# A change to a kernel

A Trainium2 kernel in Tile. Each change is traced through the code before it is run; then its result is given, and at the end why.

## The inputs

The reference program's inputs, by name, type and shape:

~~~text
L0_attn_x: float32 [8, 512, 128]
L0_attn_wq1: float32 [64, 64]
L0_attn_bq1: float32 [64]
L0_attn_wk1: float32 [64, 64]
L0_attn_bk1: float32 [64]
L0_attn_wv1: float32 [64, 64]
L0_attn_bv1: float32 [64]
L0_attn_wo1: float32 [64, 64]
L0_attn_bo1: float32 [64]
L0_attn_wq2: float32 [64, 64]
L0_attn_bq2: float32 [64]
L0_attn_wk2: float32 [64, 64]
L0_attn_bk2: float32 [64]
L0_attn_wv2: float32 [64, 64]
L0_attn_bv2: float32 [64]
L0_attn_wo2: float32 [64, 64]
L0_attn_bo2: float32 [64]
L0_attn_g1: float32 [64]
L0_attn_be1: float32 [64]
L0_attn_g2: float32 [64]
L0_attn_be2: float32 [64]
L0_attn_w_ff1: float32 [512, 128]
L0_attn_b_ff1: float32 [512]
L0_attn_w_ff2: float32 [128, 512]
L0_attn_b_ff2: float32 [128]
L0_attn_g_ff: float32 [128]
L0_attn_be_ff: float32 [128]
L0_ffn_Wg: float32 [128, 16]
L0_ffn_w1: float32 [16, 128, 512]
L0_ffn_w2: float32 [16, 512, 128]
L1_attn_Wq: float32 [128, 128]
L1_attn_Wk: float32 [128, 128]
L1_attn_Wv: float32 [128, 128]
L1_attn_Wo: float32 [128, 128]
L1_ffn_gate_w: float32 [8, 128]
L1_ffn_gate_b: float32 [8]
L1_ffn_w0: float32 [8, 256, 128]
L1_ffn_b0: float32 [8, 256]
L1_ffn_w1: float32 [8, 256, 128]
L1_ffn_b1: float32 [8, 256]
L1_ffn_w2: float32 [8, 128, 256]
L1_ffn_b2: float32 [8, 128]
~~~

## The kernel

This version passes the check below. Parts that the changes do not touch are left out, as marked.

~~~python
from contextlib import ExitStack, nullcontext
import ml_dtypes
import numpy as np
import concourse.bass as bass
import concourse.tile as tile
from concourse import mybir
from concourse.masks import make_identity
from concourse._compat import with_exitstack
F32 = mybir.dt.float32
BF16 = mybir.dt.bfloat16
I32 = mybir.dt.int32
AF = mybir.ActivationFunctionType
ALU = mybir.AluOpType
AX = mybir.AxisListType
PSUM = bass.MemoryType.PSUM
DRAM = bass.MemoryType.DRAM
P = 128
B, S, D = 8, 512, 128
T = B * S
NT = T // P
TB = S // P
DH = 64
DK = 8
NH = 16
EPS = 1e-5
DFF = 512
E0, F0 = 16, 512
CAP = T // E0
E1, H1 = 8, 256
NEG = -1.0e30
MAGIC = float(0x5F3759DF)
BLK = 256
NB = 2 * T // BLK + E1 - 1
RS = T + BLK
XW = D + 1
NSLOT = E1 * RS + E1 * BLK
# ... lines 37 to 43 stand in the diff
for _name, _n in _ROWS:
    _ROW_AT[_name] = (sum(n for _, n in _ROWS[: len(_ROW_AT)]), _n)
NROW = sum(n for _, n in _ROWS)
@with_exitstack
def recurrent_moe_kernel(ctx: ExitStack, tc: tile.TileContext, a: dict, out: bass.AP):
    nc = tc.nc
    pool = lambda name, bufs, **kw: ctx.enter_context(tc.tile_pool(name=name, bufs=bufs, **kw))
    const = pool("const", 1)
# ... lines 52 to 59 stand in the diff
        return p_pj.tile(shape, F32, tag="pj", name=name)
    def wt(shape, name, dt=F32, tag=None, bufs=2):
        return work.tile(shape, dt, tag=tag or name, name=name, bufs=bufs)
# ... lines 63 to 65 left out
    for b in range(B):
# ... lines 67 to 83 left out
    def row(name, n=TB):
        at, width = _ROW_AT[name]
# ... lines 86 to 93 left out
    wff2 = load("wff2", [P, DFF // P, D])
# ... lines 95 to 103 left out
    before = ct([P, P], "before")
# ... lines 105 to 117 left out
    xn = ct([P, NT, D], "xn")
    gw = ct([P, NT], "gw")
    gidx = ct([P, NT], "gidx", I32)
    w01 = ct([P, 2, NT], "w01")
    msb = [ct([P, 64], f"msb{i}") for i in range(2)]
    slots = dram.tile([2 * T, D], F32, name="slots")
# ... lines 124 to 127 left out
    def scattered(name, ins):
        tc.declare_no_dep(ins.ins, group=name, reason="distinct rows")
        tc.add_to_no_dep_group(name, ins.ins)
        scatters[name].append(ins.ins)
    def behind(name, ins):
        for i in scatters[name]:
# ... lines 134 to 171 stand in the diff
        w = wqkvo[layer]
        def inputs():
            if layer == 0:
                pt = transposes(z[:, tiles(b), :], "z")
                zT = wt([P, S], "zT")
                nc.scalar.copy(zT, pt)
            else:
                zT = z[:, tiles(b), :].rearrange("p n d -> p (n d)")
            zTs[s] = zT
            stks[s] = dram2.tile([2, NTERM, P, S], BF16, tag="stk", name="stk")
        def side(j):
            ps = bank([P, S], "pqk")
            nc.tensor.matmul(ps, w[:, j, :], zTs[s], start=True, stop=True)
            pc = wt([P, 3, S], "pc", BF16)
            r = wt([P, S], "r1")
# ... lines 187 to 201 stand in the diff
                else:
                    src = pc[:, 0:-n, :]
                nc.sync.dma_start(out=dst, in_=src)
        def stacks():
            for j in range(2):
                t = stk[s % 2][j]
                src = stks[s][j].rearrange("r (d h p) t -> h (r d) p t", d=DK, h=2)
                for h in range(2):
                    nc.sync.dma_start(out=t[64 * h : 64 * h + NTERM * DK], in_=src[h])
                    if b < 2:
# ... lines 212 to 217 stand in the diff
                nc.tensor.matmul(
                    pv[:, i].rearrange("p c t d -> p (c t d)"), zTs[s][:, i * P : (i + 1) * P], w[:, 2, :],
                    start=True, stop=True,
                )
            for c in range(2):
                dst = vbuf[s % 2][:, :, c, :, c * DK : (c + 1) * DK]
                if layer == 0:
                    bias = row("bv").rearrange("p i (c t d) -> p i c t d", c=2, t=8)[:, :, c]
                    nc.vector.tensor_tensor(dst, pv[:, :, c], bias, ALU.add)
                else:
# ... lines 228 to 240 stand in the diff
        nc.tensor.matmul(ps[:, 0:w], q[r, hp, qt * P : (qt + 1) * P], k[r, hp, 0:w], start=True, stop=True)
        col = 32 * u + t * 8 + c * 4 + qt
        dst = msb[s % 2][:, col : col + 1]
        if s < B:
            nc.vector.tensor_reduce(out=dst, in_=ps, axis=AX.X, op=ALU.max)
        else:
            junk = wt([P, S], "junk", BF16, bufs=1)
            nc.vector.tensor_tensor_reduce(
                out=junk[:, 0:w], in0=ps[:, 0:w], in1=dmask[:, S - w : S], scale=1.0, scalar=-3.0e38,
                op0=ALU.add, op1=ALU.max, accum_out=dst,
            )
    def flush(s, u):
        q = stk[s % 2][0]
# ... lines 254 to 264 stand in the diff
            nc.sync.dma_start(
# ... lines 266 to 281 stand in the diff
        nc.scalar.activation(et[:, t, 0:w], ps[:, 0:w], AF.Exp, scale=escale)
        if t == 3 and s >= B:
            nc.gpsimd.affine_select(
                out=et[:, :, 0:P], in_=et[:, :, 0:P], pattern=[[0, 4], [1, P]], compare_op=ALU.is_ge, fill=0.0,
# ... lines 286 to 291 stand in the diff
            avs[s, u] = p_av.tile([P, S], F32, tag="av", name="av")
        av = avs[s, u]
        et = ets.pop((s, u, kt, c))
        for t in range(4):
            nc.tensor.matmul(
                av[32 * t : 32 * t + 32, q0:S], vbuf[s % 2][:, kt, c, 4 * u + t, :], et[:, t, 0:w],
                start=(kt == 0 and c == 0), stop=(kt == TB - 1 and c == 1),
            )
    ots = {}
    def gathered(s, u):
        ot = wt([P, S], "ot")
        nc.scalar.copy(ot, avs.pop((s, u)))
        ots[s, u] = ot
    def outputs(s, u):
        ot = ots.pop((s, u))
        po = bank([P, TB, 4, 32], "po")
        for i in range(TB):
            nc.tensor.transpose(po[:, i].rearrange("p t e -> p (t e)"), ot[:, i * P : (i + 1) * P], ident)
        rc = wt([P, TB, 4, 2], "rc")
        nc.vector.reciprocal(rc, po[:, :, :, 16:18])
        if u == 0:
            ons[s] = wt([P, TB, D], "on")
        on = ons[s]
        for c in range(2):
            dst = on[:, :, 64 * u : 64 * u + 64].rearrange("p i (t c d) -> p i t c d", t=4, c=2)[:, :, :, c]
            nc.vector.tensor_tensor(
                dst, po[:, :, :, c * DK : (c + 1) * DK],
                rc[:, :, :, c : c + 1].to_broadcast([P, TB, 4, DK]), ALU.mult,
            )
# ... lines 321 to 327 stand in the diff
        onT = onTs.pop(s)
        pr = bank([P, TB, D], "pr")
        for i in range(TB):
            nc.tensor.matmul(
                pr[:, i, :], onT[:, i * P : (i + 1) * P], wqkvo[s // B][:, 3, :], start=True, stop=True
            )
        return pr
    def tail_a(b):
        st = {}
        yb = z[:, tiles(b), :]
# ... lines 338 to 355 stand in the diff
            st["yT"] = wt([P, S], "yT", bufs=1)
            nc.scalar.copy(st["yT"], pt)
            st["hT"] = wt([P, TB, S], "hTf", bufs=1)
            nc.gpsimd.tensor_add(yb, yb, row("bff2"))
        def hidden(c):
            ph = bank([P, S], "ph_f")
# ... lines 362 to 390 stand in the diff
    nc.gpsimd.iota(
        rev1, pattern=[[0, TB], [-1, E1]], base=E1, channel_multiplier=0, allow_small_or_imprecise_dtypes=True
    )
    base1 = ct([P, TB, E1], "base1")
    nc.gpsimd.iota(
        base1, pattern=[[0, TB], [RS, E1]], base=0, channel_multiplier=0, allow_small_or_imprecise_dtypes=True
    )
    def tail_b(b):
# ... lines 399 to 404 stand in the diff
                nc.gpsimd.indirect_dma_start(
# ... lines 406 to 411 stand in the diff
            th = wt([P, TB, D], "th", bufs=1)
            for i in range(TB):
                nc.scalar.activation(th[:, i, :], gm[:, i, :], AF.Tanh, scale=gw[:, b * TB + i : b * TB + i + 1])
            st["th"] = th
# ... lines 416 to 449 stand in the diff
            for n in range(2):
                oh = hot[:, n]
# ... lines 452 to 486 stand in the diff
            nc.vector.tensor_copy(gi, go)
            st["gi"] = gi
        def send(n):
            for i in range(TB):
                k = n * TB + i
                scattered("slots1", nc.gpsimd.indirect_dma_start(
# ... lines 493 to 500 stand in the diff
            st["w1"] = wt([P, F0], "w1", tag="w1")
            nc.sync.dma_start(out=st["w1"], in_=a["w1"][e])
            st["w2"] = wt([P, F0 // P, D], "w2", tag="w2")
            nc.sync.dma_start(out=st["w2"], in_=a["w2"][e].rearrange("(c p) m -> p c m", p=P))
            st["xe"] = wt([P, CAP // P, D], "xe", tag="xe")
            behind("slots", nc.sync.dma_start(
                out=st["xe"], in_=slots[e * CAP : (e + 1) * CAP, :].rearrange("(n p) d -> p n d", p=P)
            ))
        def turned():
            pt = bank([P, CAP], "pt_xe")
            for i in range(CAP // P):
                nc.tensor.transpose(pt[:, i * P : (i + 1) * P], st["xe"][:, i, :], ident)
            st["xeT"] = wt([P, CAP], "xeT", tag="xeT")
            nc.vector.tensor_copy(st["xeT"], pt)
            st["hT"] = wt([P, F0 // P, CAP], "heT", tag="heT", bufs=1)
        def hidden(c):
            ph = bank([P, 2, CAP], "ph_e")
            for i in range(2):
                nc.tensor.matmul(
                    ph[:, i, :], st["w1"][:, (c + i) * P : (c + i + 1) * P], st["xeT"], start=True, stop=True
# ... lines 521 to 540 stand in the diff
    )
    def in_turn():
        return tc.issue_after(tab["last"].ins) if "last" in tab else nullcontext()
    def table():
        f = lambda shape, name: wt(shape, name, tag=f"tb_{name}", bufs=1)
        steps = T // BLK
        thr = f([P, E1, steps], "thr")
        nc.gpsimd.iota(
            thr, pattern=[[0, E1], [BLK, steps]], base=0, channel_multiplier=0, allow_small_or_imprecise_dtypes=True
        )
        nc.vector.tensor_tensor(thr, run1.unsqueeze(2).to_broadcast([P, E1, steps]), thr, ALU.is_gt)
        nblk = f([P, E1], "nblk")
        nc.vector.tensor_reduce(out=nblk, in_=thr, axis=AX.X, op=ALU.add)
# ... lines 554 to 567 left out
        done = f([P, NB], "done")
# ... lines 569 to 582 left out
    def block(i):
        st = {}
        def loads():
# ... lines 586 to 597 left out
        def turned():
            pt = bank([P, BLK], "pt_xb")
            for n in range(2):
                nc.tensor.transpose(pt[:, n * P : (n + 1) * P], st["x"][:, n, 0:D], ident)
            st["xT"] = wt([P, BLK], "xbT", tag="xeT")
            nc.scalar.copy(st["xT"], pt)
# ... lines 604 to 606 left out
        def hidden(c):
            w = st["w"]
            ph = bank([P, 2, BLK], "ph_b")
            for j in (1, 0):
                nc.tensor.matmul(
                    ph[:, j, :], w[:, j * H1 + c * P : j * H1 + (c + 1) * P], st["xT"], start=True, stop=True
                )
            b0 = w[:, 3 * H1 + c : 3 * H1 + c + 1]
            b1 = w[:, 3 * H1 + 2 + c : 3 * H1 + 3 + c]
            both = wt([P, 2, BLK], "thb", tag="w2")
# ... lines 617 to 622 stand in the diff
            w2 = st["w"][:, 2 * H1 : 3 * H1].rearrange("p (c d) -> p c d", c=2)
            po = bank([P, 2, D], "po_b")
            for n in range(2):
                for c in range(2):
                    nc.tensor.matmul(
                        po[:, n, :], st["act"][:, c, n * P : (n + 1) * P], w2[:, c, :], start=(c == 0), stop=(c == 1)
                    )
            ob = wt([P, 2, D], "ob", tag="eo")
            b2 = st["w"][:, 3 * H1 + 4 :].unsqueeze(1).to_broadcast([P, 2, D])
            nc.vector.scalar_tensor_tensor(ob, po, 0.5, b2, ALU.mult, ALU.add)
            st["ob"] = ob
        def scatter():
            ob = st["ob"]
            for n in range(2):
                scattered("acc1", nc.gpsimd.indirect_dma_start(
                    out=acc1,
# ... lines 639 to 648 stand in the diff
            g = xn[:, 8 * (b % 2) : 8 * (b % 2) + 8, :].rearrange("p (m n) d -> p m n d", m=2)
            for n in range(2):
                r0 = n * T + b * S
                behind("acc1", nc.sync.dma_start(
                    out=g[:, n], in_=acc1[r0 : r0 + S, :].rearrange("(n p) d -> p n d", p=P)
                ))
# ... lines 655 to 663 stand in the diff
            nc.scalar.activation(g[:, 1], g[:, 0], AF.Tanh, scale=0.5)
        def close():
# ... lines 666 to 685 stand in the diff
            for j in range(i + 1):
                w = holt[:, i * P : (i + 1) * P] if j == 0 else holt[:, S + (i - j) * P : S + (i - j + 1) * P]
                nc.tensor.matmul(
                    ph[:, i], w, xv[:, b : b + 2, j, 0:DH], start=(j == 0), stop=(j == i)
                )
        for k in range(2):
            nc.scalar.copy(z[:, tiles(b + k), DH:D], ph[:, :, k, :])
    zero = wt([P, F0 // P, CAP], "zero", tag="heT", bufs=1).rearrange("p a b -> p (a b)")
    nc.gpsimd.memset(zero, 0.0)
    for i in range(T // (8 * P)):
# ... lines 696 to 702 stand in the diff
    incl = rt[1][:, 0].rearrange("p (e k) j -> p e (k j)", e=E0)
    def wide(t):
        return t.unsqueeze(2).to_broadcast([P, NT, E0])
    def route_consts():
        nc.gpsimd.memset(runs, 1.0)
        nc.gpsimd.memset(runs[:, :, 0:1], 0.0)
# ... lines 709 to 718 stand in the diff
        nc.scalar.copy(lg[:, tiles(b), :], pl)
    small = {n: ct([P, NT], f"rt_{n}") for n in ("top", "gate", "first", "loc", "valid", "base", "go", "spare")}
    sidx = ct([P, NT], "sidx", I32)
    def route0():
        top, gate, first, loc, valid, base, go, spare = small.values()
# ... lines 724 to 727 left out
        nc.vector.tensor_tensor(sh, lg, wide(top), ALU.subtract)
        nc.scalar.activation(sh, sh, AF.Exp)
        nc.vector.tensor_tensor(oh, lg, wide(top), ALU.is_equal)
        nc.vector.tensor_mul(oh, oh, rev)
        nc.vector.tensor_reduce(out=first, in_=oh, axis=AX.X, op=ALU.max)
        nc.vector.tensor_tensor(oh, oh, wide(first), ALU.is_equal)
# ... lines 734 to 743 left out
        nc.tensor.matmul(pin, before, oh, start=True, stop=True)
        nc.vector.tensor_tensor(sh, pin, incl.rearrange("p e j -> p j e"), ALU.add)
        nc.vector.tensor_mul(sh, sh, oh)
        nc.vector.tensor_reduce(out=loc, in_=sh, axis=AX.X, op=ALU.add)
        nc.vector.tensor_single_scalar(valid, loc, float(CAP), ALU.is_lt)
        nc.vector.scalar_tensor_tensor(gw, gate, 0.5, valid, ALU.mult, ALU.mult)
        nc.vector.tensor_scalar(base, first, -float(CAP), float(E0 * CAP), ALU.mult, ALU.add)
        nc.vector.tensor_add(go, base, loc)
# ... lines 752 to 755 left out
        nc.vector.tensor_single_scalar(loc, loc, float(CAP - 1), ALU.min)
        nc.vector.tensor_add(loc, loc, base)
        nc.vector.tensor_copy(gidx, loc)
    def dispatch0(b):
        for j in range(b * TB, (b + 1) * TB):
            scattered("slots", nc.gpsimd.indirect_dma_start(
# ... lines 762 to 858 stand in the diff
    level = np.zeros(S)
# ... lines 860 to 870 left out
def _extra_rows():
# ... lines 872 to 876 left out
    for h in range(NH):
        half, hp = divmod(h, 8)
        slope = float(np.float32(base ** (h + 1)))
        rest = slope / scale * np.arange(S)
        for i in range(3):
            part = rest.astype(bf)
# ... lines 883 to 898 left out
def _laid_out(z):
    def both(k):
# ... lines 901 to 919 left out
    w2 = z["L1_ffn_w2"].reshape(E1, D, H1 // P, P).transpose(0, 3, 2, 1).reshape(E1, P, H1)
# ... lines 921 to 956 left out
~~~

## The check

Each version is built for the chip and then run in the instruction-level simulator with its race detector on. The run must end, and the outputs must be finite and agree with the reference within bounds. A version can fail by a data race, a semaphore race, a deadlock, NaN or inf, wrong values, a read of memory that it has not written, or a refusal by the build. The simulator fills memory that was never written with NaN and refuses most reads of bytes that still belong to an earlier tile. Tile gives a tile its slot at its first write; tiles of one tag take their slots in the order in which the code first writes them, while other ready work may be reordered; a deadlock over slots is found when the kernel is built.

## Change 1, to the kernel above

~~~diff
--- before.py
+++ after.py
@@ -37,7 +37,8 @@
 PK = 3 * H1 + 4 + D
 NTERM = 6
 KSC = 61
-LEAD = 11
+LEAD = 12
+LAG = 2
 NQUAD = 16 * 16
 _ROWS = [("bv", D), ("bo", D), ("g12", D), ("be12", D), ("bff2", D), ("gff", D), ("beff", D), ("gate_b", E1)]
 _ROW_AT = {}
@@ -52,8 +53,8 @@
     work = pool("work", 2)
     dram = pool("dram", 1, space=DRAM)
     dram2 = pool("dram2", 2, space=DRAM)
-    p_s1 = pool("p_s1", 3, space=PSUM)
-    p_s2 = pool("p_s2", 2, space=PSUM)
+    p_s1 = pool("p_s1", 2, space=PSUM)
+    p_s2 = pool("p_s2", 3, space=PSUM)
     p_av = pool("p_av", 1, space=PSUM)
     p_pj = pool("p_pj", 2, space=PSUM)
     def bank(shape, name):
@@ -134,38 +135,74 @@
             tc.add_manual_dep(
                 ins.ins, i.name, mybir.DependencyInfo(mybir.DependencyClass.Sync, mybir.DependencyReason.DATA)
             )
+    first_e, last_e = 10.0, 82.0
+    first_b, last_b = 16 * B + 40.0, 248.0
     def tiles(b):
         return slice(b * TB, (b + 1) * TB)
-    def rstd_of(var, n, tag):
-        v = wt([P, n], f"nv_{tag}", bufs=2)
-        nc.vector.tensor_scalar_add(v, var, EPS)
-        h = wt([P, n], f"nh_{tag}", I32, bufs=2)
-        nc.vector.tensor_single_scalar(h, v.bitcast(I32), 1, ALU.arith_shift_right)
-        y = wt([P, n], f"ny_{tag}", bufs=2)
-        nc.vector.tensor_scalar(y.bitcast(I32), h, -1.0, MAGIC, ALU.mult, ALU.add)
-        t = wt([P, n], f"nt_{tag}", bufs=2)
+    def stats_of(srcs, name, into):
+        n = len(srcs)
+        mv = wt([P, n, 2], f"mv_{name}", bufs=4)
+        for k, src in enumerate(srcs):
+            st = wt([P, 6], "bnst", bufs=4)
+            nc.vector.bn_stats(st, src)
+            nc.vector.bn_aggr(mv[:, k, :], st)
+            if k % 2 and k + 1 < n:
+                yield
+        v, y, t = (wt([P, n], f"n{c}_{name}", bufs=4 if c == "y" else 2) for c in "vyt")
+        nc.gpsimd.tensor_scalar_add(v, mv[:, :, 1], EPS)
+        nc.gpsimd.tensor_scalar(y.bitcast(I32), v.bitcast(I32), -0.5, MAGIC, ALU.mult, ALU.add)
         for _ in range(3):
-            nc.vector.tensor_mul(t, y, y)
-            nc.vector.scalar_tensor_tensor(t, t, -0.5, v, ALU.mult, ALU.mult)
-            nc.vector.scalar_tensor_tensor(y, t, 1.5, y, ALU.add, ALU.mult)
-        return y
-    def stats_of(src, mv):
-        st = wt([P, 6], "bnst", bufs=4)
-        nc.vector.bn_stats(st, src)
-        nc.vector.bn_aggr(mv, st)
-    def normalized(dst, src, mv, rs):
-        nc.vector.tensor_scalar(dst, src, mv, rs, ALU.subtract, ALU.mult)
+            nc.gpsimd.tensor_mul(t, y, y)
+            nc.gpsimd.tensor_mul(t, t, v)
+            nc.gpsimd.tensor_scalar(t, t, -0.5, 1.5, ALU.mult, ALU.add)
+            nc.gpsimd.tensor_mul(y, y, t)
+        into[name] = mv, y
+    def normalized(dsts, srcs, stats, eng):
+        mv, rs = stats
+        for k, (dst, src) in enumerate(zip(dsts, srcs)):
+            eng.tensor_scalar(dst, src, mv[:, k, 0:1], rs[:, k : k + 1], ALU.subtract, ALU.mult)
+            yield
     def transposes(src, name):
         pt = bank([P, S], f"pt_{name}")
         for i in range(TB):
             nc.tensor.transpose(pt[:, i * P : (i + 1) * P], src[:, i, :], ident)
         return pt
-    todo = []
-    def at(time, fn):
-        todo.append((time, len(todo), fn))
+    chains, running, done = [], [], set()
+    def chain(*steps):
+        chains.append(list(steps))
     def spread(steps, start, end):
-        for i, fn in enumerate(steps):
-            at(start + (end - start) * (i + 0.5) / len(steps), fn)
+        n = len(steps)
+        steps = [(start + (end - start) * (i + 0.5) / n, fn) for i, fn in enumerate(steps) if fn is not None]
+        chain(*((t, *fn) if isinstance(fn, tuple) else (t, fn, True) for t, fn in steps))
+    def light(fn):
+        return (fn, False)
+    def advance(entry):
+        try:
+            next(entry[0])
+        except StopIteration:
+            entry[1].pop(0)
+            return False
+        return True
+    def start(c):
+        g = c[0][1]()
+        if g is None:
+            c.pop(0)
+            return
+        entry = (g, c)
+        if advance(entry):
+            running.append(entry)
+    def gap(time):
+        running[:] = [e for e in running if advance(e)]
+        heavy = 0
+        while True:
+            busy = [e[1] for e in running]
+            ready = [c for c in chains if c and c[0][0] <= time and not any(c is x for x in busy)]
+            ready = [c for c in ready if not c[0][2] or heavy == 0 or (heavy == 1 and c[0][0] < time - 1.0)]
+            if not ready:
+                return
+            c = min(ready, key=lambda c: c[0][0])
+            heavy += c[0][2]
+            start(c)
     zTs, stks = {}, {}
     def prep(s):
         layer, b = divmod(s, B)
@@ -187,15 +224,21 @@
             if layer == 0:
                 bias = bqk[:, j : j + 1]
                 nc.scalar.activation(pc[:, 0, :], ps, AF.Identity, bias=bias, scale=1.0)
+                yield
                 nc.vector.scalar_tensor_tensor(r, ps, bias, pc[:, 0, :], ALU.add, ALU.subtract)
             else:
                 nc.scalar.copy(pc[:, 0, :], ps)
+                yield
                 nc.vector.tensor_tensor(r, ps, pc[:, 0, :], ALU.subtract)
+            yield
             nc.scalar.copy(pc[:, 1, :], r)
             nc.gpsimd.tensor_tensor(pc[:, 2, :], r, pc[:, 1, :], ALU.subtract)
+            yield
+            yield
+            yield
             d = stks[s][j]
-            terms = ([(0, 3, 0), (3, 2, 1)], [(5, 1, 2)]) if j == 0 else ([], [(0, -3, 0), (3, -2, 0), (5, -1, 0)])
-            for first, n, part in terms[0] + terms[1]:
+            terms = [(0, 3, 0), (3, 2, 1), (5, 1, 2)] if j == 0 else [(0, -3, 0), (3, -2, 0), (5, -1, 0)]
+            for first, n, part in terms:
                 dst = d[first : first + abs(n)].rearrange("r o t -> o r t")
                 if n > 0:
                     src = pc[:, part : part + 1, :].to_broadcast([P, n, S])
@@ -212,6 +255,7 @@
                         nc.scalar.dma_start(
                             out=t[64 * h + NTERM * DK : 64 * h + 64], in_=a["ext"][layer, j, h]
                         )
+            done.add(("stacks", s))
         def values():
             pv = bank([P, TB, 2, 8, DK], "pv")
             for i in range(TB):
@@ -228,13 +272,22 @@
                     nc.vector.tensor_copy(dst, pv[:, :, c])
             if layer == 0:
                 nc.gpsimd.tensor_add(z[:, tiles(b), :], z[:, tiles(b), :], row("bo"))
-        return [inputs, lambda: side(0), lambda: side(1)], stacks, values
+            done.add(("values", s))
+        t = 16 * (s - 1)
+        if s == 0:
+            return [inputs, lambda: side(0), lambda: side(1), stacks, values]
+        t0, t1, t2 = (-LEAD + 1.0, -LEAD + 3.0, -LEAD + 5.0) if s == 1 else (t - 7.0, t - 5.0, t - 3.0)
+        chain(
+            (t0, inputs, True), (t1, lambda: side(0), True), (t2, lambda: side(1), True),
+            (t + 0.1, stacks, False), (t + LAG + 0.6, values, True),
+        )
     def head(u, c, t):
         half, tt = divmod(t, 2)
         return half, 4 * u + 2 * tt + c
     def score1(s, u, qt, c, t):
         q, k = stk[s % 2]
         half, hp = head(u, c, t)
+        assert ("stacks", s) in done
         w = (qt + 1) * P if s >= B else S
         r = slice(64 * half, 64 * half + KSC)
         ps = p_s1.tile([P, S], F32, tag="s1", name="s1")
@@ -254,11 +307,13 @@
         pm = bank([32, P], "pm")
         nc.tensor.transpose(pm, msb[s % 2][:, 32 * u : 32 * u + 32], ident)
         mp = wt([32, 3, P], "mp", BF16)
-        r = wt([32, 2, P], "mr")
+        r = wt([32, P], "mr")
         nc.scalar.activation(mp[:, 0, :], pm, AF.Copy, scale=-1.0)
-        nc.vector.scalar_tensor_tensor(r[:, 0, :], pm, -1.0, mp[:, 0, :], ALU.mult, ALU.subtract)
-        nc.scalar.copy(mp[:, 1, :], r[:, 0, :])
-        nc.vector.tensor_tensor(mp[:, 2, :], r[:, 0, :], mp[:, 1, :], ALU.subtract)
+        yield
+        nc.vector.scalar_tensor_tensor(r, pm, -1.0, mp[:, 0, :], ALU.mult, ALU.subtract)
+        nc.scalar.copy(mp[:, 1, :], r)
+        yield
+        nc.vector.tensor_tensor(mp[:, 2, :], r, mp[:, 1, :], ALU.subtract)
         d = dram2.tile([3, 32, P], BF16, tag="mxd", name="mxd")
         nc.sync.dma_start(out=d.rearrange("c r t -> r c t"), in_=mp)
         for h in range(2):
@@ -266,16 +321,18 @@
                 out=q[64 * h + KSC : 64 * h + 64, 4 * u : 4 * u + 4, :],
                 in_=d[:, 16 * h : 16 * h + 16, :].rearrange("c (p n) t -> c p (n t)", p=4),
             )
+        done.add(("flush", s, u))
     escale = float(DK**-0.5)
     avs, ets, ons = {}, {}, {}
     def score2(s, u, kt, c, t):
         q, k = stk[s % 2]
         half, hp = head(u, c, t)
+        assert ("flush", s, u) in done
         q0 = kt * P if s >= B else 0
         w = S - q0
         r = slice(64 * half, 64 * half + 64)
         if t == 0:
-            ets[s, u, kt, c] = wt([P, 4, S], "et")
+            ets[s, u, kt, c] = wt([P, 4, S], "et", bufs=3)
         ps = p_s2.tile([P, S], F32, tag="s2", name="s2")
         nc.tensor.matmul(ps[:, 0:w], k[r, hp, kt * P : (kt + 1) * P], q[r, hp, q0:S], start=True, stop=True)
         et = ets[s, u, kt, c]
@@ -286,6 +343,7 @@
                 base=0, channel_multiplier=-1,
             )
     def weigh(s, u, kt, c):
+        assert ("values", s) in done
         q0 = kt * P if s >= B else 0
         w = S - q0
         if kt == 0 and c == 0:
@@ -321,7 +379,7 @@
     onTs = {}
     def out_turned(s):
         pt = transposes(ons.pop(s), "on")
-        onT = wt([P, S], "onT", bufs=1)
+        onT = wt([P, S], "onT", tag="yT", bufs=1)
         nc.scalar.copy(onT, pt)
         onTs[s] = onT
     def projected(s):
@@ -338,18 +396,14 @@
         def residual():
             pr = projected(b)
             nc.vector.tensor_tensor(yb, pr, yb, ALU.add)
+        halves = [z[:, b * TB + i, m * DH : (m + 1) * DH] for i in range(TB) for m in range(2)]
+        wholes = [z[:, b * TB + i, :] for i in range(TB)]
+        def stats12():
+            yield from stats_of(halves, "12", st)
         def norms():
-            mv = wt([P, 2 * TB, 2], "mv12")
-            for i in range(TB):
-                for m in range(2):
-                    stats_of(z[:, b * TB + i, m * DH : (m + 1) * DH], mv[:, 2 * i + m, :])
-            rs = rstd_of(mv[:, :, 1], 2 * TB, "12")
-            for i in range(TB):
-                for m in range(2):
-                    half = z[:, b * TB + i, m * DH : (m + 1) * DH]
-                    n = 2 * i + m
-                    normalized(half, half, mv[:, n, 0:1], rs[:, n : n + 1])
+            yield from normalized(halves, halves, st["12"], nc.gpsimd)
             nc.gpsimd.tensor_mul(yb, yb, row("g12"))
+            yield
             nc.gpsimd.tensor_add(yb, yb, row("be12"))
         def turned():
             pt = transposes(yb, "y")
@@ -362,29 +416,26 @@
             nc.tensor.matmul(ph, wff1[:, c * P : (c + 1) * P], st["yT"], start=True, stop=True)
             nc.scalar.activation(st["hT"][:, c, :], ph, AF.Relu, bias=bff1[:, c : c + 1], scale=1.0)
         def back(i):
-            if i == 0:
-                st["po"] = bank([P, TB, D], "po_f")
+            po = bank([P, D], "po_f")
             for c in range(DFF // P):
                 nc.tensor.matmul(
-                    st["po"][:, i, :], st["hT"][:, c, i * P : (i + 1) * P], wff2[:, c, :],
-                    start=(c == 0), stop=(c == DFF // P - 1),
+                    po, st["hT"][:, c, i * P : (i + 1) * P], wff2[:, c, :], start=(c == 0), stop=(c == DFF // P - 1)
                 )
-            if i == TB - 1:
-                nc.vector.tensor_tensor(yb, st["po"], yb, ALU.add)
+            nc.vector.tensor_tensor(yb[:, i, :], po, yb[:, i, :], ALU.add)
+        def stats():
+            yield from stats_of(wholes, "f", st)
         def norm():
-            mv = wt([P, TB, 2], "mvf")
-            for i in range(TB):
-                stats_of(z[:, b * TB + i, :], mv[:, i, :])
-            rs = rstd_of(mv[:, :, 1], TB, "4")
-            for i in range(TB):
-                t = z[:, b * TB + i, :]
-                normalized(t, t, mv[:, i, 0:1], rs[:, i : i + 1])
+            yield from normalized(wholes, wholes, st["f"], nc.gpsimd)
             nc.gpsimd.tensor_mul(yb, yb, row("gff"))
+            yield
             nc.gpsimd.tensor_add(yb, yb, row("beff"))
-        steps = [lambda: out_turned(b), residual, norms, lambda: None, turned]
-        steps += [lambda c=c: hidden(c) for c in range(DFF // P)]
-        steps += [lambda i=i: back(i) for i in range(TB)]
-        return steps + [norm]
+            done.add(("tail", b))
+        t = 16 * (b + 1) + LAG + 1.0
+        steps = [(t + 0.4, lambda: out_turned(b), True), (t + 1.0, residual, True), (t + 1.4, stats12, False)]
+        steps += [(t + 4.0, norms, False), (t + 7.0, turned, True)]
+        steps += [(t + 7.6 + 0.5 * c, lambda c=c: hidden(c), True) for c in range(DFF // P)]
+        steps += [(t + 9.8 + 0.5 * i, lambda i=i: back(i), True) for i in range(TB)]
+        chain(*steps, (t + 11.8, stats, False), (t + 14.0, norm, False))
     run1 = ct([P, E1], "run1")
     nc.gpsimd.memset(run1, 0.0)
     rev1 = ct([P, TB, E1], "rev1")
@@ -399,6 +450,7 @@
         st = {}
         yb, xb = z[:, tiles(b), :], x[:, tiles(b), :]
         def fetch():
+            assert ("tail", b) in done and ("experts",) in done
             gm = wt([P, TB, D], "gm")
             for i in range(TB):
                 j = b * TB + i
@@ -406,6 +458,7 @@
                     out=gm[:, i, :], out_offset=None, in_=eout,
                     in_offset=bass.IndirectOffsetOnAxis(ap=gidx[:, j : j + 1], axis=0),
                 )
+                yield
             st["gm"] = gm
         def gates():
             gm = st["gm"]
@@ -416,34 +469,44 @@
         def combine():
             gm, th = st["gm"], st["th"]
             nc.vector.scalar_tensor_tensor(gm, th, 1.0, gm, ALU.add, ALU.mult)
+            yield
             for i in range(TB):
                 j = b * TB + i
                 nc.vector.scalar_tensor_tensor(gm[:, i, :], gm[:, i, :], gw[:, j : j + 1], z[:, j, :], ALU.mult, ALU.mult)
+                if i % 2:
+                    yield
             nc.vector.tensor_add(xb, xb, gm)
-        def norm():
-            mv = wt([P, TB, 2], "mvf")
-            for i in range(TB):
-                stats_of(x[:, b * TB + i, :], mv[:, i, :])
-            rs = rstd_of(mv[:, :, 1], TB, "4")
+        def stats():
             xs = wt([P, 2, TB, XW], "xs", bufs=1)
             nc.gpsimd.iota(
                 xs.bitcast(I32)[:, :, :, D], pattern=[[T, 2], [P, TB]], base=b * S, channel_multiplier=1
             )
-            for i in range(TB):
-                normalized(xs[:, 0, i, 0:D], x[:, b * TB + i, :], mv[:, i, 0:1], rs[:, i : i + 1])
+            st["xs"] = xs
+            yield from stats_of([x[:, b * TB + i, :] for i in range(TB)], "f", st)
+        def norm():
+            xs = st["xs"]
+            for h in range(2):
+                i = slice(2 * h, 2 * h + 2)
+                mv, rs = st["f"]
+                for i in (2 * h, 2 * h + 1):
+                    nc.vector.tensor_scalar(
+                        xs[:, 0, i, 0:D], x[:, b * TB + i, :], mv[:, i, 0:1], rs[:, i : i + 1], ALU.subtract, ALU.mult
+                    )
+                yield
             nc.scalar.copy(xs[:, 1, :, 0:D], xs[:, 0, :, 0:D])
-            st["xs"] = xs
         def turned():
             pt = bank([P, S], "pt_x1")
             for i in range(TB):
                 nc.tensor.transpose(pt[:, i * P : (i + 1) * P], st["xs"][:, 0, i, 0:D], ident)
             nc.scalar.copy(yb.rearrange("p n d -> p (n d)"), pt)
+            done.add(("input", b))
         def logits():
             pl = bank([P, TB, E1], "pl1")
             for i in range(TB):
                 nc.tensor.matmul(pl[:, i, :], z[:, b * TB + i, :], gwT, start=True, stop=True)
             lg = wt([P, TB, E1], "lg1")
             nc.vector.tensor_tensor(lg, pl, row("gate_b"), ALU.add)
+            yield
             tops = wt([P, 2, TB], "tops")
             hot = wt([P, 2, TB, E1], "hot")
             fst = wt([P, TB], "fst1")
@@ -452,35 +515,44 @@
                 wide = lambda t: t.unsqueeze(2).to_broadcast([P, TB, E1])
                 nc.vector.tensor_reduce(out=tops[:, n, :], in_=lg, axis=AX.X, op=ALU.max)
                 nc.vector.tensor_tensor(oh, lg, wide(tops[:, n, :]), ALU.is_equal)
+                yield
                 nc.vector.tensor_mul(oh, oh, rev1)
                 nc.vector.tensor_reduce(out=fst, in_=oh, axis=AX.X, op=ALU.max)
+                yield
                 nc.vector.tensor_tensor(oh, oh, wide(fst), ALU.is_equal)
                 if n == 0:
                     nc.vector.scalar_tensor_tensor(lg, oh, NEG, lg, ALU.mult, ALU.add)
-            st["tops"], st["hot"] = tops, hot
+                yield
+            st["hot"] = hot
             e2 = wt([P, TB], "e2")
             nc.vector.tensor_sub(e2, tops[:, 1, :], tops[:, 0, :])
-            nc.scalar.activation(e2, e2, AF.Exp)
-            st["e2"] = e2
             both = wt([P, TB, E1], "both")
             nc.vector.tensor_add(both, hot[:, 0], hot[:, 1])
+            nc.scalar.activation(e2, e2, AF.Exp)
             st["both"] = both
+            yield
+            w = w01[:, :, tiles(b)]
+            nc.gpsimd.tensor_scalar_add(w[:, 0, :], e2, 1.0)
+            yield
+            nc.vector.reciprocal(w[:, 0, :], w[:, 0, :])
+            nc.gpsimd.tensor_mul(w[:, 1, :], e2, w[:, 0, :])
         def places():
-            hot, both, e2 = st["hot"], st["both"], st["e2"]
+            hot, both = st["hot"], st["both"]
             pp = bank([P, 2, TB * E1], "pp1")
             flat = both.rearrange("p i e -> p (i e)")
             nc.tensor.matmul(pp[:, 0, :], before, flat, start=True, stop=True)
             nc.tensor.matmul(pp[:, 1, :], ones, flat, start=True, stop=True)
-            w = w01[:, :, tiles(b)]
-            nc.vector.tensor_scalar_add(w[:, 0, :], e2, 1.0)
-            nc.vector.reciprocal(w[:, 0, :], w[:, 0, :])
-            nc.vector.tensor_mul(w[:, 1, :], e2, w[:, 0, :])
-            loc = wt([P, TB, E1], "loc1")
-            nc.vector.tensor_tensor(loc, pp[:, 0, :].rearrange("p (i e) -> p i e", e=E1), base1, ALU.add)
+            loc = wt([P, 2, TB, E1], "loc1")
+            nc.scalar.copy(loc.rearrange("p n i e -> p n (i e)"), pp)
+            yield
+            nc.gpsimd.tensor_add(loc[:, 0], loc[:, 0], base1)
             for i in range(TB):
-                nc.vector.tensor_add(loc[:, i, :], loc[:, i, :], run1)
-                nc.vector.tensor_tensor(run1, pp[:, 1, i * E1 : (i + 1) * E1], run1, ALU.add)
-            nc.vector.tensor_tensor(hot, hot, loc.unsqueeze(1).to_broadcast([P, 2, TB, E1]), ALU.mult)
+                nc.gpsimd.tensor_add(loc[:, 0, i, :], loc[:, 0, i, :], run1)
+                nc.gpsimd.tensor_add(run1, loc[:, 1, i, :], run1)
+            for n in range(2):
+                nc.gpsimd.tensor_mul(hot[:, n], hot[:, n], loc[:, 0])
+            for _ in range(6):
+                yield
             go = wt([P, 2 * TB], "go1")
             nc.vector.tensor_reduce(out=go, in_=hot.rearrange("p n i e -> p (n i) e"), axis=AX.X, op=ALU.add)
             gi = wt([P, 2 * TB], "gi1", I32)
@@ -493,8 +565,15 @@
                     out=slots1, out_offset=bass.IndirectOffsetOnAxis(ap=st["gi"][:, k : k + 1], axis=0),
                     in_=st["xs"][:, n, i, :], in_offset=None,
                 ))
-        return [fetch, lambda: None, gates, lambda: None, combine, norm, turned, logits, places,
-                lambda: send(0), lambda: send(1)]
+                yield
+            if n:
+                done.add(("sent", b))
+        t = max(last_e + 1.0 + 8.0 * b, 16 * (b + 1) + LAG + 17.0)
+        chain(
+            (t, fetch, False), (t + 2.5, gates, False), (t + 3.1, combine, False), (t + 4.2, stats, False),
+            (t + 6.8, norm, False), (t + 7.6, turned, True), (t + 8.4, logits, True), (t + 10.4, places, True),
+            (t + 12.6, lambda: send(0), False), (t + 13.6, lambda: send(1), False),
+        )
     def expert(e):
         st = {}
         def loads():
@@ -521,20 +600,25 @@
                 )
             nc.scalar.activation(st["hT"][:, c : c + 2, :], ph, AF.Relu)
         def back(i):
-            if i == 0:
-                st["po"] = bank([P, CAP // P, D], "po_e")
+            po = bank([P, D], "po_e")
             for c in range(F0 // P):
                 nc.tensor.matmul(
-                    st["po"][:, i, :], st["hT"][:, c, i * P : (i + 1) * P], st["w2"][:, c, :],
-                    start=(c == 0), stop=(c == F0 // P - 1),
+                    po, st["hT"][:, c, i * P : (i + 1) * P], st["w2"][:, c, :], start=(c == 0), stop=(c == F0 // P - 1)
                 )
+            if i == 0:
+                st["eo"] = wt([P, CAP // P, D], "eo", tag="eo")
+            eo = st["eo"]
+            nc.scalar.copy(eo[:, i, :], po)
             if i == CAP // P - 1:
-                eo = wt([P, CAP // P, D], "eo", tag="eo")
-                nc.vector.tensor_copy(eo, st["po"])
                 nc.sync.dma_start(
                     out=eout[e * CAP : (e + 1) * CAP, :].rearrange("(n p) d -> p n d", p=P), in_=eo
                 )
-        return loads, [turned, lambda: hidden(0), lambda: hidden(2), lambda: back(0), lambda: back(1)]
+                if e == E0 - 1:
+                    done.add(("experts",))
+        w = (last_e - first_e) / E0
+        t = first_e + w * e
+        chain((t - w * 0.7, loads, False))
+        spread([turned, None, lambda: hidden(0), lambda: hidden(2), None, lambda: back(0), lambda: back(1)], t, t + w * 1.1)
     tab = {}
     nc.sync.dma_start(
         out=slots1[E1 * RS :, :].rearrange("(k r) d -> k (r d)", r=BLK), in_=a["pads"][E1:].rearrange("k r d -> k (r d)")
@@ -617,6 +701,7 @@
             th, h0 = both[:, 0], both[:, 1]
             nc.scalar.activation(th, ph[:, 1, :], AF.Tanh, bias=st["hb"][:, c : c + 1], scale=0.5)
             nc.scalar.activation(h0, ph[:, 0, :], AF.Identity, bias=b0, scale=1.0)
+            yield
             nc.vector.scalar_tensor_tensor(h0, ph[:, 1, :], b1, h0, ALU.add, ALU.mult)
             nc.vector.scalar_tensor_tensor(st["act"][:, c, :], th, 1.0, h0, ALU.add, ALU.mult)
         def back():
@@ -639,10 +724,17 @@
                     out_offset=bass.IndirectOffsetOnAxis(ap=st["x"].bitcast(I32)[:, n, D : D + 1], axis=0),
                     in_=ob[:, n, :], in_offset=None,
                 ))
-        return loads, [turned, lambda: hidden(0), lambda: hidden(1), back, scatter]
+                yield
+        w = (last_b - first_b) / NB
+        t = first_b + w * i
+        chain((t - 0.62 * w, loads, False))
+        spread(
+            [turned, None, lambda: hidden(0), lambda: hidden(1), None, None, back, None, light(scatter)], t, t + 1.35 * w
+        )
     def stored1(b):
         pr = projected(B + b)
         nc.scalar.copy(z[:, tiles(b), :], pr)
+        done.add(("kept", b))
     def finish(b):
         st = {}
         def loads():
@@ -655,9 +747,13 @@
             st["g"] = g
         def mix():
             g = st["g"]
+            assert ("kept", b) in done
             for i in range(TB):
                 j = b * TB + i
                 nc.scalar.activation(g[:, 0, i, :], g[:, 0, i, :], AF.Copy, scale=w01[:, 0, j : j + 1])
+            yield
+            for i in range(TB):
+                j = b * TB + i
                 nc.vector.scalar_tensor_tensor(
                     g[:, 0, i, :], g[:, 1, i, :], w01[:, 1, j : j + 1], g[:, 0, i, :], ALU.mult, ALU.add
                 )
@@ -666,20 +762,25 @@
             g = st["g"]
             nc.vector.scalar_tensor_tensor(g[:, 0], g[:, 1], 1.0, g[:, 0], ALU.add, ALU.mult)
             nc.vector.scalar_tensor_tensor(g[:, 0], z[:, tiles(b), :], 0.5, g[:, 0], ALU.mult, ALU.mult)
+            yield
             nc.vector.tensor_add(g[:, 0], g[:, 0], x[:, tiles(b), :])
             nc.sync.dma_start(
                 out=out[b * S : (b + 1) * S, :].rearrange("(n p) d -> p n d", p=P), in_=g[:, 0]
             )
-        return loads, [mix, close]
+        t = max(16 * (B + b + 1) + LAG + 3.0, last_b + 3.0 + 1.2 * b)
+        chain((t, loads, False), (t + 1.0, mix, False), (t + 1.8, close, False))
+    st0 = {}
+    def stats0(b):
+        return stats_of([x[:, b * TB + i, :] for i in range(TB)], "f0", st0.setdefault(b, {}))
     def norm0(b):
-        mv = wt([P, TB, 2], "mvf")
-        for i in range(TB):
-            stats_of(x[:, b * TB + i, :], mv[:, i, :])
-        rs = rstd_of(mv[:, :, 1], TB, "4")
-        for i in range(TB):
-            normalized(xn[:, b * TB + i, :], x[:, b * TB + i, :], mv[:, i, 0:1], rs[:, i : i + 1])
+        yield from normalized(
+            [xn[:, b * TB + i, :] for i in range(TB)], [x[:, b * TB + i, :] for i in range(TB)], st0[b]["f0"],
+            nc.vector,
+        )
         nc.scalar.copy(z[:, tiles(b), 0:DH], xn[:, tiles(b), 0:DH])
+        done.add(("norm0", b))
     def smooth(b):
+        assert ("norm0", b) in done and ("norm0", b + 1) in done
         ph = bank([P, TB, 2, DH], "ph_holt")
         xv = xn.rearrange("p (b i) d -> p b i d", i=TB)
         for i in range(TB):
@@ -696,7 +797,7 @@
         nc.scalar.dma_start(
             out=slots[i * 8 * P : (i + 1) * 8 * P, :].rearrange("(p n) d -> p (n d)", p=P), in_=zero
         )
-    rt = [wt([P, 4, S], "et").rearrange("p k (j e) -> p k j e", e=E0) for _ in range(2)]
+    rt = [wt([P, 4, S], "et", bufs=3).rearrange("p k (j e) -> p k j e", e=E0) for _ in range(2)]
     lg, sh, oh, rev = (rt[0][:, k] for k in range(4))
     incl = rt[1][:, 0].rearrange("p j e -> p e j")
     runs = rt[1][:, 1].rearrange("p (e k) (l j) -> p e (k l j)", e=E0, l=1)
@@ -709,10 +810,12 @@
         nc.gpsimd.iota(
             rev, pattern=[[0, NT], [-1, E0]], base=E0, channel_multiplier=0, allow_small_or_imprecise_dtypes=True
         )
+    def turned0(b):
+        pt = transposes(xn[:, tiles(b), :], "xn")
+        st0["x", b] = wt([P, S], "r1")
+        nc.scalar.copy(st0["x", b], pt)
     def logits0(b):
-        pt = transposes(xn[:, tiles(b), :], "xn")
-        xT = wt([P, S], "r1")
-        nc.scalar.copy(xT, pt)
+        xT = st0["x", b]
         pl = bank([P, TB, E0], "pl")
         for i in range(TB):
             nc.tensor.matmul(pl[:, i, :], xT[:, i * P : (i + 1) * P], wg, start=True, stop=True)
@@ -762,97 +865,60 @@
                 out=slots, out_offset=bass.IndirectOffsetOnAxis(ap=sidx[:, j : j + 1], axis=0),
                 in_=xn[:, j, :], in_offset=None,
             ))
-    t0 = -40.0
-    k = 0
-    def now(fn):
-        nonlocal k
-        at(t0 + 0.001 * k, fn)
-        k += 1
-    now(lambda: norm0(0))
-    now(lambda: norm0(1))
-    now(lambda: smooth(0))
-    for s in range(2):
-        steps, stacks, values = prep(s)
-        if s == 0:
-            for fn in steps + [stacks, values]:
-                now(fn)
-        else:
-            spread(steps, -10.0, -3.0)
-            at(0.1, stacks)
-            at(1.6, values)
-    now(route_consts)
-    for b in range(2, B):
-        at(-LEAD + 0.7 * (b - 2), lambda b=b: norm0(b))
-    for b in range(2, B, 2):
-        at(-LEAD + 0.7 * b + 0.2, lambda b=b: smooth(b))
+    def straight(fn):
+        for _ in fn() or ():
+            pass
+    for fn in [lambda: stats0(0), lambda: stats0(1), lambda: norm0(0), lambda: norm0(1), lambda: smooth(0), *prep(0)]:
+        straight(fn)
+    route_consts()
+    for s in range(1, 2 * B):
+        prep(s)
     for b in range(B):
-        at(-LEAD + 0.7 * b + 0.35, lambda b=b: logits0(b))
-    at(-LEAD + 6.0, route0)
-    for b in range(B):
-        at(-LEAD + 6.5 + 0.5 * b, lambda b=b: dispatch0(b))
-    for s in range(2, 2 * B):
-        steps, stacks, values = prep(s)
-        t = 16 * (s - 1)
-        spread(steps, t - 8, t - 1)
-        at(t + 0.1, stacks)
-        at(t + 1.6, values)
+        t = -LEAD + 0.8 * b
+        steps = [(t - 1.6, lambda b=b: stats0(b), False), (t + 0.2, lambda b=b: norm0(b), False)] if b >= 2 else []
+        chain(*steps, (t + 1.4, lambda b=b: turned0(b), True), (t + 2.0, lambda b=b: logits0(b), True))
+        if b % 2 and b > 1:
+            chain((t + 1.5, lambda b=b: smooth(b - 1), True))
+    t = -LEAD + 8.2
+    chain((t, route0, True), *((t + 0.5, lambda b=b: dispatch0(b), False) for b in range(B)))
     for s in range(2 * B):
         for u in range(2):
-            at(16 * s - LEAD + 8 * (u + 1) + 0.01, lambda s=s, u=u: flush(s, u))
-            at(16 * s + 8 * (u + 1) + 0.99, lambda s=s, u=u: gathered(s, u))
-            at(16 * s + 8 * (u + 1) + 1.8, lambda s=s, u=u: outputs(s, u))
-    first_e, last_e = 12.0, 84.0
+            chain((16 * s - LEAD + 8 * (u + 1) + 0.4, lambda s=s, u=u: flush(s, u), True))
+            chain((16 * s + 8 * (u + 1) + LAG + 0.6, lambda s=s, u=u: outputs(s, u), True))
     for e in range(E0):
-        loads, steps = expert(e)
-        w = (last_e - first_e) / E0
-        t = first_e + w * e
-        at(t - w * 0.7, loads)
-        spread(steps, t, t + w * 1.1)
+        expert(e)
     for b in range(B):
-        t = 16 * (b + 1) + 2.5
-        spread(tail_a(b), t, t + 12.5)
-        t = max(86.0 + 8.3 * b, 16 * (b + 1) + 15.2)
-        spread(tail_b(b), t, t + 6.5)
-    at(16 * B + 22.0, table)
-    first_b, last_b = 16 * B + 26.0, 246.0
-    w = (last_b - first_b) / NB
+        tail_a(b)
+        tail_b(b)
+    chain((first_b - 3.0, table, False))
     for i in range(NB):
-        loads, steps = block(i)
-        t = first_b + w * i
-        at(t - w, loads)
-        spread(steps, t, t + 0.98 * w)
+        block(i)
     for b in range(B):
-        t = 16 * (B + b + 1) + 2.6
-        at(t, lambda b=b: out_turned(B + b))
-        at(t + 0.8, lambda b=b: stored1(b))
-        t = max(16 * (B + b + 1) + 4.0, last_b + 2.0 + 1.2 * b)
-        loads, steps = finish(b)
-        at(t, loads)
-        spread(steps, t + 1.0, t + 2.5)
-    todo.sort(key=lambda e: (e[0], e[1]))
-    queue = iter(todo)
-    pending = next(queue, None)
-    def run_to(time):
-        nonlocal pending
-        while pending is not None and pending[0] < time:
-            pending[2]()
-            pending = next(queue, None)
+        t = 16 * (B + b + 1) + LAG + 1.4
+        chain((t, lambda b=b: out_turned(B + b), True), (t + 0.6, lambda b=b: stored1(b), True))
+        finish(b)
     def parts(g):
         s, n = divmod(g, 16)
         u, n = divmod(n, 8)
         kt, c = divmod(n, 2)
         return s, u, kt, c
-    for g in range(-LEAD, NQUAD + 1):
-        run_to(g)
+    E = mybir.EngineType
+    ctx.enter_context(tc.manual_schedule(engines={E.PE, E.Activation, E.DVE, E.SP}))
+    for g in range(-LEAD, NQUAD + LAG):
         for i, t in enumerate((0, 2, 1, 3)):
             if 0 <= g < NQUAD:
                 score2(*parts(g), t)
             if g + LEAD < NQUAD:
                 score1(*parts(g + LEAD), t)
-            if i == 1 and 1 <= g:
-                weigh(*parts(g - 1))
-            run_to(g + (i + 1) / 4)
-    run_to(1.0e9)
+            if i == 1 and LAG <= g:
+                weigh(*parts(g - LAG))
+                if (g - LAG) % 8 == 7:
+                    gathered(*divmod((g - LAG) // 8, 2))
+            gap(g + i / 4)
+    g = float(NQUAD + LAG)
+    while running or any(chains):
+        gap(g)
+        g += 0.25
 def _holt_matrix():
     al = be = 0.1
     m = np.zeros((S, S))
~~~

### Trace

1. Hunks in order.
- `LEAD` 12, `LAG` 2. PSUM: `p_s1` 2, `p_s2` 3.
- `stats_of`: Newton iteration on GpSimd, tags `mv_*`, `ny_*` (4), `nv_*`, `nt_*` (2); `chain`/`gap` scheduler.
- `side`, `stacks`, `values`: yields, times. `flush`: `mr` is [32,P]. `et` bufs 3. `onT` joins tag `yT`, bufs 1.
- `tail_a`: norms on GpSimd, `po_f` per tile.
- `tail_b`: `xs` iota earlier, `w01`, `loc1`, `run1`, `hot` on GpSimd.
- `expert`: `po_e` per i. `block.hidden` yields holding `ph_b`.
- `finish`, `stats0`, `turned0` (tag `r1`), new main loop, `manual_schedule` on PE, Activation, DVE, SP.

2. PSUM banks: 2+3+1+2 = 8, as before. `po_f`, `po_e` each hold one group with `start=(c == 0)` in its own tile.

3. Operands. Every new GpSimd operand (`mv`, `v`, `y`, `t`, `z`, `e2`, `w01`, `loc`, `base1`, `run1`, `hot`) is in SBUF; `pp` is evacuated first by `nc.scalar.copy(loc..., pp)`. The seed becomes MAGIC − 0.5·bits, at most half a unit from the shifted form before fp32 rounding, and three Newton steps follow. The step y·(1.5 − 0.5·v·y²) is the same algebra. `run1` gains `loc[:, 1, i, :]`, the former `pp[:, 1, ...]`. The Trainium skill does not say whether GpSimd takes two pointer scalars in `tensor_scalar`; this stays open.

4. Scheduler rules. `gap` runs at every quarter, with time g + i/4. A generator advances one yield per gap, and its chain's next step can start in the gap where it ends. One heavy step starts per gap, a second only if more than 1.0 late. With the engine order fixed, a tile whose first write precedes, on the same engine, the last reader of its slot's owner closes a cycle.

5. Asserts. `stacks(s)` is at 16(s−1)+0.1 and `score1(s)` starts at g = 16s−12. `flush(s,0)` starts at 16s−3.5, ends two gaps later, and `score2(s,0)` starts at 16s; `flush(s,1)` ends near 16s+5 against 16s+8. `values(s)` at 16s−13.4 follows the last `weigh(s−2)`, g = 16s−15, so `vbuf[s%2]` is free. `("experts",)`: w = 4.5, e = 15 starts at 77.5, `back(1)` at 77.5 + 4.95·6.5/7 = 82.1, gap 82.25; `fetch(0)` is at 83.0, a margin of three gaps. `("tail",7)`: `norm` at 131+14 = 145, done about 146.25; `fetch(7)` at max(139,147). `side(j)` for layer 1, s = 8: `inputs` at 105, `turned` of `tail_b(0)` at 90.6; s = 15: 217 against 154.6. All hold.

6. Tag `et`, bufs 3, with `rt[0]`, `rt[1]`. First writes: `route_consts` before the loop, `lg` from −10. `route0` at −3.8 is the last reader; is it after `logits0(7)`? That is at −12+5.6+2.0 = −4.4, earlier, and `min` picks the earliest time among ready chains. `logits0(7)` is ready only after `turned0(7)` at −5.0, after `norm0(7)` from −6.2, four yields, ended about −5.0. Heavy backlog delays `route0` as well, since older steps go first. `et(g)` is written at g, read by `weigh` at g+2, i = 1; `et(g+2)` is written at i = 0 of that trip: three live. `et(g+3)` follows. Three slots suffice.

7. Tag `yT`, bufs 1. `onT(b)` written at 16(b+1)+3.4, read by `residual` at +4.0. `yT(b)` at +10.0, read by `hidden` until +12.1. Next `onT` at +19.4. Layer 1: `out_turned(B)` at 147.4, `yT(7)` done at 140.1. Lifetimes are disjoint.

8. Tag `r1`, bufs 2, in the prologue. `turned0(b)` at −10.6+0.8b, `logits0(b)` at −10.0+0.8b; `side(0)` of s = 1 at −9.0, `side(1)` at −7.0. `r` is written one gap after start and last read two gaps after. Heavy starts: −11 `inputs`; −10.5 T0; −10 L0; −9.75 T1; −9.0 L1 (−9.2); −8.75 side(0) or T2 (both −9.0 up to float rounding; the earlier chain wins a tie). Then the other at −8.5, L2 at −8.25. Live at most: x2 and r. T3 (−8.2) starts −8.0, after L2 and after r's readers (by −8.0, since running entries advance first). Smooth(2) at −7.75, L3 −7.25, then T4 (−7.4) −7.0, side(1) −6.75, r at −6.5, L4 −6.5, smooth(4) and T5 from −6.25. r's readers issue at −6.25 first. Two slots hold.

9. Tag `pj`, bufs 2, tiles held across yields: `pqk` one gap, `pm` one gap, `ph_b` one gap. `pl1` and `pp1` are read before their first yield. A held tile from gap n is read at the head of gap n+1, since `running` advances first. Within gap n, at most one more heavy step starts. Does that step take more than one bank? `turned`, `hidden`, `back`, `outputs` take one; `route0` may take several, each read in turn, and the lines are left out. With one slot held, those rotate through the other or wait on a DVE read issued later; `route0` at −3.75 and `flush(0,0)` (−3.6) at −3.5 are ordered safely, `route0` first. The `table` step is light and some of its lines are left out.

10. Tags `nv_f`, `nt_f` (2), `mv_f`, `ny_f` (4), shared by `tail_a` and `tail_b`. `tail_a(b)` stats at 16b+30.8, `tail_b(b)` at 87.2+8b; each `v`,`t` lives inside one final advance. `mv_f0`: `stats0(b)` at −13.6+0.8b, `norm0(b)` ends about −10.6+0.8b. `stats0(b+4)` begins at −10.4+0.8b, just after. b = 2: `norm0` starts −10.0, four yields, last read at −9.25; `stats0(6)` at −8.8. The count fits four.

11. `xs`, bufs 1: iota of b+1 at t+8+4.2 = t+12.2, while `send(0)` of b is at t+12.6 and `send(1)` at t+13.6. So `xs(b+1)` is first written, in code order, before the last readers of `xs(b)` are issued. Numbers: b = 0, t = 83; `send` at 95.6 and 96.6; b = 1, t = max(91, 51) = 91, `stats` at 95.2. The iota and the sends are both on GpSimd, which is outside the `manual_schedule` set, so the sends may pass the iota. Do the sends depend on something stuck behind it? They need `gi`, from DVE: `places(0)` starts 94.25, seven yields, `tensor_reduce` and `tensor_copy(gi, go)` at 96.0. The first fixed-order user of `xs(1)` is `norm(1)` on DVE at 97.8, later than `gi(0)`. `logits(0)` from 92.0 has nine yields, ending at 94.25, so `gi` lands at 96.0, still before 97.8. No cycle, given Pool reordering of ready work.

12. `gm` bufs 2, `th` bufs 1: `gm(b)` from t to about t+4.5, `th(b)` from t+2.5 to t+3.1, spacing 8. Tag `w2` in blocks and `xeT` overlap of 1.35w: w = 80/39 = 2.05; `both` tiles of block i at +0.77 and +1.08, each read one gap later. `ob` (tag `eo`) at +2.0, scattered at +2.6 to +2.9; the next at +4.05. `st["act"]` is allocated in lines left out.

13. `behind("slots1")` in `table` at 165 follows the last `send(1)` at 147+13.6 = 160.6 plus four yields. `table` at 165 follows `places(7)`. `behind("acc1")`: last scatter at 245.95+2.62 = 248.6, finish loads from 251. `finish` halves of `xn`: b and b+2 share; early t = 251+1.2b, `close(0)` at 252.8–253.25, `loads(2)` at 253.4. `mix(7)` at 262 follows `stored1(7)` at 260. Order holds.

14. No certain fault was met. The riskiest new access is the iota into `xs` issued before the previous sends; it closes because GpSimd is absent from `engines={E.PE, E.Activation, E.DVE, E.SP}` and `gi` precedes `norm`. Residual risks are a slot deadlock there or in unseen block tags, then a refusal of a GpSimd operand or of SBUF space for the third `et`. The forecast is a pass, with modest confidence.

Verdict before the run: it passes the check (chance of passing: 50 in 100).

### Result

The version passed the check.

## Why change 1 passed

A near version deadlocked:

~~~text
DeadlockException: Deadlock detected!
Tile xs_5720 (needed by I-5721, InstIota from kernel.py::476) is waiting for a slot of tag 'xs' (without tag= or offset=, a tile's tag is its name) of pool 'work' (bufs=1); all of that tag's slots are held by xs_5212.
Tile mv_f0_407 (needed by I-410, InstBNStatsAggregate from kernel.py::148) is waiting for a slot of tag 'mv_f0' (without tag= or offset=, a tile's tag is its name) of pool 'work' (bufs=2); all of that tag's slots are held by mv_f0_305, mv_f0_347.
[cut]
~~~

From that version to this one (the hunks that bear on the fault; 8 others are left out):

~~~diff
--- before.py
+++ after.py
@@ -137,10 +137,10 @@
             )
     first_e, last_e = 10.0, 82.0
-    first_b, last_b = 16 * B + 30.0, 246.0
+    first_b, last_b = 16 * B + 40.0, 248.0
     def tiles(b):
         return slice(b * TB, (b + 1) * TB)
     def stats_of(srcs, name, into):
         n = len(srcs)
-        mv = wt([P, n, 2], f"mv_{name}")
+        mv = wt([P, n, 2], f"mv_{name}", bufs=4)
         for k, src in enumerate(srcs):
             st = wt([P, 6], "bnst", bufs=4)
@@ -149,5 +149,5 @@
             if k % 2 and k + 1 < n:
                 yield
-        v, y, t = (wt([P, n], f"n{c}_{name}") for c in "vyt")
+        v, y, t = (wt([P, n], f"n{c}_{name}", bufs=4 if c == "y" else 2) for c in "vyt")
         nc.gpsimd.tensor_scalar_add(v, mv[:, :, 1], EPS)
         nc.gpsimd.tensor_scalar(y.bitcast(I32), v.bitcast(I32), -0.5, MAGIC, ALU.mult, ALU.add)
@@ -770,10 +774,12 @@
         return stats_of([x[:, b * TB + i, :] for i in range(TB)], "f0", st0.setdefault(b, {}))
     def norm0(b):
-        normalized(
+        yield from normalized(
             [xn[:, b * TB + i, :] for i in range(TB)], [x[:, b * TB + i, :] for i in range(TB)], st0[b]["f0"],
             nc.vector,
         )
         nc.scalar.copy(z[:, tiles(b), 0:DH], xn[:, tiles(b), 0:DH])
+        done.add(("norm0", b))
     def smooth(b):
+        assert ("norm0", b) in done and ("norm0", b + 1) in done
         ph = bank([P, TB, 2, DH], "ph_holt")
         xv = xn.rearrange("p (b i) d -> p b i d", i=TB)
@@ -870,10 +876,9 @@
     for b in range(B):
         t = -LEAD + 0.8 * b
-        if b >= 2:
-            chain((t - 1.6, lambda b=b: stats0(b), False), (t + 0.4, lambda b=b: norm0(b), False))
-        chain((t + 1.0, lambda b=b: turned0(b), True), (t + 1.6, lambda b=b: logits0(b), True))
+        steps = [(t - 1.6, lambda b=b: stats0(b), False), (t + 0.2, lambda b=b: norm0(b), False)] if b >= 2 else []
+        chain(*steps, (t + 1.4, lambda b=b: turned0(b), True), (t + 2.0, lambda b=b: logits0(b), True))
         if b % 2 and b > 1:
-            chain((t + 1.0, lambda b=b: smooth(b - 1), True))
-    t = -LEAD + 7.6
+            chain((t + 1.5, lambda b=b: smooth(b - 1), True))
+    t = -LEAD + 8.2
     chain((t, route0, True), *((t + 0.5, lambda b=b: dispatch0(b), False) for b in range(B)))
     for s in range(2 * B):
~~~

The rule comes from the code and the message: under `manual_schedule` the DVE order is fixed, so a tile first written on DVE needs a free slot before the DVE readers issued after it can run. The tightest case is tag `mv_f0`.

In the near version `stats0(b)` starts at −13.6+0.8b and `norm0(b)` at −11.6+0.8b. So `stats0(2)`, `stats0(3)` and `stats0(4)` start at −12.0, −11.0 and −10.25, and `norm0(2)` starts at −10.0. Three tiles are live against bufs=2. The `bn_aggr` of the third waits for a slot whose reader stands behind it on DVE. This fits the message: `mv_f0_407` waits on `mv_f0_305` and `mv_f0_347`, likely b = 4 on b = 2 and 3.

Here `wt([P, n, 2], f"mv_{name}", bufs=4)` closes it. `norm0(2)` last reads at −9.25, `stats0(5)` at −9.5 is the fourth live tile, and `stats0(6)` starts at −8.75. The `ny_` tags get four slots too.

The `xs` line of the message is likely a consequence of the stalled DVE. The near version's `tail_b` times are not among the printed hunks. The passing version issues the iota first (95.2 against 95.6) and still builds, since GpSimd is outside `engines={...}`. The near version gave no program. The chip was not run.

The trace in hindsight. Step 10 decided it: four `mv_f0` tiles live, four slots. Step 14 ranked the `xs` iota as riskiest, although `mv_f0` has no spare slot.

Step 8 is false in "L3 −7.25". `logits0(3)` is due at −7.6 and no other heavy step is ready, so it starts at −7.5. The times after it are one gap earlier as well: T4 at −7.25, side(1) at −7.0, `r` and L4 at −6.75, and the readers of `r` at −6.5, ahead of T5 in that gap. The count of two holds.

Step 10's "87.2+8b" for `tail_b(b)` is off for b = 7, where t = max(139, 147) = 147 puts `stats` at 151.2; the slot count is not affected.

The pass settles, for the build and simulator, the GpSimd pointer scalars, the third `et` and the `xs` order. Steps 9 and 12 rested on left-out lines.

To carry over. When a change separates a tile's writer from its reader by scheduled times on an engine whose order is fixed, count for each tag the tiles written before the oldest one's last reader is issued, and compare that count with `bufs`.
